# A change to a kernel

A Trainium2 kernel in raw Bass. Each change is traced through the code before it is run; then its result is given, and at the end why.

## The inputs

From the reference program:

~~~python
kernel_name = 'mk_gps_d1_gnn_r32_751fc2'
~~~

The reference program's inputs, by name, type and shape:

~~~text
x: float32 [3125, 256]
src: int32 [50000]
dst: int32 [50000]
edge_weight: float32 [50000]
L0_gnn_weight: float32 [64, 256]
L0_gnn_gamma: float32 [256]
L0_gnn_beta: float32 [256]
L0_mix_ln1_g: float32 [256]
L0_mix_ln1_b: float32 [256]
L0_mix_Wx: float32 [256, 256]
L0_mix_bx: float32 [256]
L0_mix_Wq: float32 [32, 4]
L0_mix_Wk: float32 [32, 4]
L0_mix_Wv: float32 [32, 32]
L0_mix_Wo: float32 [256, 256]
L0_mix_bo: float32 [256]
L0_mix_ln2_g: float32 [256]
L0_mix_ln2_b: float32 [256]
L0_mix_W1: float32 [256, 1024]
L0_mix_b1: float32 [1024]
L0_mix_W2: float32 [1024, 256]
L0_mix_b2: float32 [256]
L0_ffn_W_gat: float32 [256, 16]
L0_ffn_att_src: float32 [4, 4]
L0_ffn_att_dst: float32 [4, 4]
L0_ffn_b_gat: float32 [16]
L0_ffn_ln_gamma: float32 [16]
L0_ffn_ln_beta: float32 [16]
L0_ffn_W1: float32 [4, 256, 512]
L0_ffn_b1: float32 [4, 512]
L0_ffn_W2: float32 [4, 512, 256]
L0_ffn_b2: float32 [4, 256]
L0_ffn_edge_index: int32 [2, 32768]
~~~

## The kernel

This version passes the check below. Parts that the changes do not touch are left out, as marked.

~~~python
from contextlib import ExitStack
import concourse.bass as bass
from concourse import mybir
from concourse.alu_op_type import AluOpType as ALU
ACT = mybir.ActivationFunctionType
AX = mybir.AxisListType
F32, F16, I32, U32 = mybir.dt.float32, mybir.dt.float16, mybir.dt.int32, mybir.dt.uint32
ds = bass.ds
P = 128
N, D = 3125, 256
T = 25
LAST = N - (T - 1) * P
NP = T * P
KT = D // P
EPS = 1e-5
E1, C1 = 50000, 392
FULL1, REST1 = E1 // C1, E1 % C1
CH = 2 * ((P * C1 + T * (2 * P - 1)) // (2 * P))
TURNS = CH // 16
BATCH, BATCH2 = 14, 16
E2, C2 = 32768, 288
BASE, DIGITS = 15, 3
HEADS, DH, KR = 8, 32, 4
QN = HEADS * KR
QKVN = 2 * QN + D
FF = 1024
FM = FF // P
NE, FE = 4, 512
EM = FE // P
GH = 4
ROW2 = 2 * GH + GH * NE
SUMS = GH + GH * NE
PART = 5
PARTS_N = T // PART
GROUPS = T // 4
RING, LEAD = 6, 6
PASS_AT, PREFIX_AT, COLUMNS_AT, STEPS = (None, 0, 216), 10, 32, 176
BUNCH = 8
PIECES = ((0, 48), (48, 96), (96, 144), (144, 192), (192, 240), (240, 272), (272, 288))
ORDER = (2, 3, 4, 0, 1, 5, 6)
HC = C2 // GROUPS
BIG = 1.0e30
ROUND = 12582912.0
LOADS = ["x", "src", "dst", "edge_weight", "L0_gnn_weight", "L0_gnn_gamma", "L0_gnn_beta", "L0_mix_ln1_g",
# ... lines 45 to 48 left out
class Chain:
    def __init__(self, eng, sem):
        self.eng, self.sem, self.n = eng, sem, 0
    def __call__(self, ins):
        ins.then_inc(self.sem, 1)
        self.n = self.n + 1
        self.eng.wait_ge(self.sem, self.n)
    def go(self, ins):
        ins.then_inc(self.sem, 1)
        self.n = self.n + 1
    def join(self):
        self.eng.wait_ge(self.sem, self.n)
    def apart(self, count, at_once, step):
        with self.eng.Fori(0, count // at_once) as i:
            for q in range(at_once):
                step(i * at_once + q).then_inc(self.sem, 1)
        self.n = self.n + count
        self.join()
    def loop(self, count, per, body):
        base = self.n
        with self.eng.Fori(0, count) as i:
            self.n = base + i * per
            body(i)
        self.n = base + count * per
def pass_at(j):
    n = 2 if j >= PASS_AT[2] else 1
    return n, j - PASS_AT[n]
def columns_at(at):
    first = max(0, min(STEPS, at - COLUMNS_AT))
    return range(C2 * first // STEPS, C2 * min(STEPS, max(0, at + 1 - COLUMNS_AT)) // STEPS)
def tiles_in_pairs(eng, work):
    with eng.Fori(0, T // 2) as i:
        work(2 * i, 0)
        work(2 * i + 1, 1)
    work(T - 1, 0)
def tiles_ahead(eng, ahead, work):
    ahead(0, 0)
    with eng.Fori(0, T // 2) as i:
        ahead(2 * i + 1, 1)
        work(2 * i, 0)
        ahead(2 * i + 2, 0)
        work(2 * i + 1, 1)
    work(T - 1, 0)
def tiles_two_ahead(eng, ahead, work):
    ahead(0, 0)
    ahead(1, 1)
    with eng.Fori(0, (T - 3) // 2) as i:
        ahead(2 * i + 2, 0)
        work(2 * i, 0)
        ahead(2 * i + 3, 1)
        work(2 * i + 1, 1)
    ahead(T - 1, 0)
    for t in range(T - 3, T):
        work(t, (t - T + 1) % 2)
def groups_ahead(eng, ahead, work):
    ahead(0, 0, 4)
    for g in range(GROUPS):
        work(g, g % 2, 4, lambda: ahead(g + 1, (g + 1) % 2, 4 if g + 1 < GROUPS else 1))
    work(GROUPS, GROUPS % 2, 1, lambda: None)
def build(nc, A, out):
    with ExitStack() as ctx:
        def sb(name, shape, dt=F32):
            return ctx.enter_context(nc.sbuf_tensor(name, shape, dt))
        def sem(name):
            return ctx.enter_context(nc.semaphore(name))
        X = sb("X", [P, T, D])
        XN = sb("XN", [P, T, D])
        RQ = sb("RQ", [P, 8208])
        RR = sb("RR", [P, 11232])
        RT = sb("RT", [P, 6400])
        def cut(region, start, *shape):
            size = 1
            for s in shape:
                size *= s
            v = region[:, start:start + size]
            if len(shape) == 2:
                return v.rearrange("p (a b) -> p a b", a=shape[0])
            if len(shape) == 3:
                return v.rearrange("p (a b c) -> p a b c", a=shape[0], b=shape[1])
            return v
        xn_flat = XN[:, :, :].rearrange("p t d -> p (t d)")
        onehot = RQ[:, :].bitcast(F16)
        KW = BASE * C2 // 2
# ... lines 132 to 137 left out
        BD = cut(RQ, at, KT, QKVN); at += KT * QKVN
        bxb = cut(RQ, at, KT, P); at += KT * P
        SRC = cut(RQ, at, C1).bitcast(I32); at += C1
        DST = cut(RQ, at, C1).bitcast(I32); at += C1
        WT = cut(RQ, at, C1)
        QKV = cut(RQ, 0, T, QKVN)
        AG = XN[:, :, :]
# ... lines 145 to 149 left out
        counts = RR[:, 0:C1 * T // 2].bitcast(F16)
# ... lines 151 to 155 left out
        which, of_edge, of_chunk = bunches[0], bunches[1:3], bunches[3:5]
# ... lines 157 to 161 left out
        HID = [cut(RR, 2048 + 4096 * b, FM, 512) for b in range(2)]
        SQ = cut(RR, 0, T, D)
        G = cut(RR, 0, C2, ROW2)
# ... lines 165 to 171 left out
        FLG = cut(RR, C2 * (ROW2 + 3 * GH), 2, C2)
# ... lines 173 to 176 left out
        tmp_s = RT[:, 0:13 * C1]
# ... lines 178 to 181 left out
        ROWS = [cut(RT, D * s, D) for s in range(16)]
        SW = [cut(RT, 4096 + P * r, P) for r in range(8)]
        H2T = [cut(RT, 1280 + 1024 * b, KT, 512) for b in range(2)]
        W2s = cut(RT, 3328, FM, D)
        EHID = [cut(RT, 16 * ROW2 + 2048 * b, EM, 512) for b in range(2)]
# ... lines 187 to 189 left out
        iota_f = sb("iota_f", [P, P])
# ... lines 191 to 214 left out
        RS = sb("RS", [P, 2048])
        REC = cut(RS, 0, CH + 16, 4)
# ... lines 217 to 219 left out
        MADD = cut(RS, P, P)
        DG = cut(RS, 3 * P, GH, P)
        HT = cut(RS, 7 * P, T, ROW2)
        DG2 = cut(RS, 7 * P + T * ROW2, GH, P)
        K0, K1, K2 = sb("K0", [P, CH]), sb("K1", [P, CH]), sb("K2", [P, CH])
        K16 = sb("K16", [P, C1], F16)
        KI = sb("KI", [P, C2], I32)
        POSI = sb("POSI", [P, CH], I32)
        VAL = sb("VAL", [P, C2])
        DST_OFF, SRC_OFF = VAL[:, :], KI[:, :].bitcast(F32)
        cnts = sb("cnts", [P, 6, 64])
        blk_i = sb("blk_i", [P, CH // 2], I32)
        DSTS = sb("DSTS", [P, C2])
        SRCSI = sb("SRCSI", [P, C2], I32)
# ... lines 234 to 243 left out
        Y = [y_of(RR, 1600, 4), y_of(RR, 1600 + NE * 4 * D, 4), y_of(RQ, 0, 4), y_of(RQ, NE * 4 * D, 4),
             y_of(xn_flat, 0, 4), y_of(RT, 0, 4), y_of(RT, NE * 4 * D, 1)]
        B = [ctx.enter_context(nc.psum_tensor(f"bank{i}", [P, 512], F32)) for i in range(8)]
        table1 = nc.dram_tensor("table1", [NP, D], F32, kind="Internal").ap()
        recs = nc.dram_tensor("recs", [P * CH, 4], F32, kind="Internal").ap()
        table2 = nc.dram_tensor("table2", [NP, ROW2], F32, kind="Internal").ap()
        corr = nc.dram_tensor("corr", [NP + P, ROW2], F32, kind="Internal").ap()
        sums2 = nc.dram_tensor("sums2", [P * C2, ROW2], F32, kind="Internal").ap()
        y_dram = nc.dram_tensor("y_dram", [NE, NP, D], F32, kind="Internal").ap()
        (consts, padded, padded2, x_in, edges1_in, edges2_in, recs_zeroed, bd_zeroed, weights_in, signs,
         vec_step, stats_ready, root_ready, cnt_ready, pre_ready, pos1_ready, wxt_ready, wxt_out, wc_ready,
         wc_out, hh_ready, xr_ready, tp_done, t_out, proj_done, proj_out, sup_ready, mlp_in, recs_back,
         kmax_in, kmax_out, exp_go, exp_done, kv_done, kv_out, qc_ready, qt_done, qt_out, at_done, at_out,
         n2_ready, tp2_done, t2_out, hp_done, hid_out, op_done, fx_added, bias_added, op_added, perm_ready, perm_used, place_ready, pick_ready, hist_ready, hist_used,
         sorted2_ready, edge_in, idx2_ready, ends_ready, chunks_ready, sw_ready, seg_done,
         seg_added, bn_go, bn_done, act_bn, experts_in, n3_ready, tp3_done, t3_out, h_done, h_out,
         tab2_ready, tab2_out, carry_go, carry_done, esc_go, esc_done, sums_ready, sums_out, head_in, corr_blank, corr_zeroed, corr_ready, corr_out, corr_in, node_go, node_done,
         nodes_in, gate_go, gate_done, ep_done, ehid_out, eo_done, eo_out, gates_ready, gt_done, gt_out, diag_ready, gb_done, gb_added, combined, out_done) = (
            sem(n) for n in (
                "consts padded padded2 x_in edges1_in edges2_in recs_zeroed bd_zeroed weights_in signs "
                "vec_step stats_ready root_ready cnt_ready pre_ready pos1_ready wxt_ready wxt_out wc_ready "
                "wc_out hh_ready xr_ready tp_done t_out proj_done proj_out sup_ready mlp_in recs_back "
                "kmax_in kmax_out exp_go exp_done kv_done kv_out qc_ready qt_done qt_out at_done at_out "
                "n2_ready tp2_done t2_out hp_done hid_out op_done fx_added bias_added op_added perm_ready perm_used place_ready pick_ready hist_ready hist_used "
                "sorted2_ready edge_in idx2_ready ends_ready chunks_ready sw_ready seg_done "
                "seg_added bn_go bn_done act_bn experts_in n3_ready tp3_done t3_out h_done h_out "
# ... lines 270 to 277 left out
        N_CONSTS = 11
# ... lines 279 to 299 left out
        PARTS = ((0, 1, 2, 3), (1, 0, 3, 2), (2, 3, 0, 1), (3, 2, 1, 0))
        MINUS = ((1, 0), (2, 0), (3, 0), (1, 3), (2, 1), (3, 2))
# ... lines 302 to 305 left out
        def load_y(eng, g):
            tiles = 4 if g < GROUPS else 1
            for e in range(NE):
                eng.dma_start(Y[g][:, e, :, :], y_dram[e, g * 512:g * 512 + tiles * P, :].rearrange(
                    "(t p) d -> p t d", p=P)).then_inc(y_in[g], 16)
        block = ctx.enter_context(nc.Block())
        @block.sync
        def _(sp):
            for b in range(2):
                sp.sem_inc(sup_out[b], 16)
            for s in range(4):
                sp.sem_inc(y_out[s], 16)
            sp.wait_ge(padded, 7)
            sp.dma_start(recs.rearrange("(p c) f -> p (c f)", p=P), RT[:, 0:CH * 4]).then_inc(recs_zeroed, 16)
            for name, tile in (("src", SRC), ("dst", DST), ("edge_weight", WT)):
                a = A[name]
                sp.dma_start(tile[0:FULL1, :], a[0:FULL1 * C1].rearrange("(p c) -> p c", c=C1)).then_inc(edges1_in, 16)
                sp.dma_start(tile[FULL1:FULL1 + 1, 0:REST1],
                             a[FULL1 * C1:E1].rearrange("(p c) -> p c", p=1)).then_inc(edges1_in, 16)
            x = A["x"]
            sp.dma_start(X[:, 0:T - 1, :], x[0:(T - 1) * P, :].rearrange("(t p) d -> p t d", p=P)).then_inc(x_in, 16)
            sp.dma_start(X[0:LAST, T - 1, :], x[(T - 1) * P:N, :]).then_inc(x_in, 16)
            sp.wait_ge(padded2, 2)
            p0, c0 = NP // C2, NP % C2
            head = C2 - c0
            full = (E2 - head) // C2
            rest = E2 - head - full * C2
            for r, tile in ((0, SRC2I), (1, DST2I)):
                e = A["L0_ffn_edge_index"][r:r + 1, :]
                sp.dma_start(tile[p0:p0 + 1, c0:C2], e[:, 0:head]).then_inc(edges2_in, 16)
                sp.dma_start(tile[p0 + 1:p0 + 1 + full, :],
                             e[:, head:head + full * C2].rearrange("a (p c) -> (a p) c", c=C2)).then_inc(edges2_in, 16)
                sp.dma_start(tile[p0 + 1 + full:p0 + 2 + full, 0:rest], e[:, E2 - rest:E2]).then_inc(edges2_in, 16)
            def store(t, b):
                sp.wait_ge(sup_ready, t + 1)
                sp.dma_start(table1[ds(t * P, P), :], ring_s[b]).then_inc(sup_out[b], 16)
            tiles_in_pairs(sp, store)
            sp.wait_ge(corr_blank, 2)
# ... lines 344 to 347 left out
            for h in range(2):
                sp.wait_ge(scattered[h], 16 * C1 // 2)
            sp.dma_start(REC[:, 0:CH, :], recs.rearrange("(p c) f -> p c f", p=P)).then_inc(recs_back, 16)
            sp.wait_ge(sorted2_ready, 1)
            sp.dma_start(dedge[1:P, 0:1], DSTS[0:P - 1, C2 - 1:C2]).then_inc(edge_in, 16)
            sp.dma_start(nedge[0:P - 1, 0:1], DSTS[1:P, 0:1]).then_inc(edge_in, 16)
            sp.wait_ge(seg_added, 4 + CH // 2)
            sp.dma_start(EW1, A["L0_ffn_W1"].rearrange("e (k p) n -> p e k n", p=P)).then_inc(experts_in, 16)
            sp.dma_start(EW2, A["L0_ffn_W2"].rearrange("e (k p) n -> p e k n", p=P)).then_inc(experts_in, 16)
# ... lines 357 to 369 left out
            for g in (2, 3, 4):
                load_y(sp, g)
            sp.wait_ge(sums_out, 16 * len(PIECES))
            load_y(sp, 0)
            sp.wait_ge(corr_out, 16)
# ... lines 375 to 381 left out
                                 X[:, 4 * g:4 * g + 4, :]).then_inc(out_done, 16)
                else:
                    sp.dma_start(out[(T - 1) * P:N, :], X[0:LAST, T - 1, :]).then_inc(out_done, 16)
            sp.wait_ge(out_done, 16 * (GROUPS + 1))
        @block.gpsimd
        def _(gp):
            gp.memset(RT[:, 0:CH * 4], 0.0).then_inc(padded, 1)
            gp.memset(SRC, 0).then_inc(padded, 1)
            gp.memset(DST, 0).then_inc(padded, 1)
            gp.memset(WT, 0.0).then_inc(padded, 1)
            gp.memset(X[:, T - 1, :], 0.0).then_inc(padded, 1)
            gp.memset(REC[:, :, :], 0.0).then_inc(padded, 1)
            gp.iota(flat_i[:, :], pattern=[[1, C2]], base=0, channel_multiplier=C2).then_inc(padded, 1)
            gp.iota(iota[:, :], pattern=[[1, 512]], base=0, channel_multiplier=0,
                    allow_small_or_imprecise_dtypes=True).then_inc(consts, 1)
            gp.iota(iota_f[:, :], pattern=[[1, P]], base=0, channel_multiplier=0,
                    allow_small_or_imprecise_dtypes=True).then_inc(consts, 1)
            gp.iota(rowid[:, :], pattern=[[0, 1]], base=0, channel_multiplier=1,
                    allow_small_or_imprecise_dtypes=True).then_inc(consts, 1)
            gp.iota(jrow, pattern=[[2 * P, CH // 2]], base=0, channel_multiplier=0,
                    allow_small_or_imprecise_dtypes=True).then_inc(consts, 1)
            gp.memset(ones[:, :], 1.0).then_inc(consts, 1)
            gp.memset(epsc[:, :], EPS).then_inc(consts, 1)
            gp.memset(dedge[:, :], -1.0).then_inc(consts, 1)
            gp.memset(nedge[:, :], -1.0).then_inc(consts, 1)
            gp.memset(BD, 0.0).then_inc(bd_zeroed, 1)
            gp.memset(blank, 0.0).then_inc(corr_blank, 1)
            gp.wait_ge(corr_blank, 1)
            gp.memset(blank[:, :, 0:GH], -BIG).then_inc(corr_blank, 1)
            gp.memset(hmask[:, :], 1.0).then_inc(consts, 1)
            gp.wait_ge(consts, 9)
            hm = hmask[:, :].rearrange("p (h d) -> p h d", h=HEADS)
            gp.affine_select(out=hm, in_=hm, compare_op=ALU.is_ge, fill=0.0, base=0,
                             pattern=[[-KR, HEADS], [0, DH]], channel_multiplier=1).then_inc(consts, 1)
            gp.wait_ge(consts, 10)
            gp.affine_select(out=hm, in_=hm, compare_op=ALU.is_ge, fill=0.0, base=KR - 1,
                             pattern=[[KR, HEADS], [0, DH]], channel_multiplier=-1).then_inc(consts, 1)
            gp.wait_ge(pos1_ready, 1)
            gp.wait_ge(recs_zeroed, 16)
            at_index = lambda tile, c: bass.IndirectOffsetOnAxis(ap=tile[:, c:c + 1].bitcast(U32), axis=0)
            for c in range(C1):
                h, turn = c // BATCH % 2, c // (2 * BATCH)
                if c % BATCH == 0 and turn:
                    gp.wait_ge(scattered[h], 16 * BATCH * turn)
                gp.indirect_dma_start(recs, at_index(POSI, c), REC[:, c, :], None).then_inc(scattered[h], 16)
            gp.wait_ge(chunks_ready, 1)
            gp.wait_ge(op_done, 8 + T)
            for b in range(2):
                gp.wait_ge(sup_out[b], 16 + 16 * ((T + 1 - b) // 2))
            for j in range(CH):
                if j >= 16:
                    gp.wait_ge(seg_done, j - 15)
                gp.indirect_dma_start(ROWS[j % 16], None, table1, at_index(POSI, j)).then_inc(slot[j % 16], 16)
            gp.wait_ge(tab2_out, 16)
            gp.wait_ge(idx2_ready, 1)
            gp.indirect_dma_start(head, None, table2, at_index(headi, 0)).then_inc(head_in, 16)
            for c in range(C2):
# ... lines 439 to 441 left out
                gp.indirect_dma_start(G[:, c, :], None, table2, at_index(SRCSI, c)).then_inc(rows2_in[h], 16)
            gp.wait_ge(sums_out, 16 * len(PIECES))
            gp.wait_ge(ends_ready, 1)
            for t in range(T):
# ... lines 446 to 450 left out
        def _(act):
# ... lines 452 to 457 left out
            act.sem_inc(eo_out, 2)
            act.wait_ge(bd_zeroed, 1)
            for dst, src in weights:
                act.dma_start(dst, src, allow_slow_non_contiguous=True).then_inc(weights_in, 16)
            def root(k, tile, var):
                act.wait_ge(stats_ready, k)
                act.activation(tile, var, ACT.Sqrt, bias=epsc[:, 0:1], scale=1.0).then_inc(root_ready, 1)
            act.wait_ge(consts, N_CONSTS)
            root(1, rstd[:, :], mv[:, :, 1])
            root(2, rstd2[:, :], mv2[:, :, 1])
            act.wait_ge(wxt_ready, 1)
            for k in range(KT):
                act.activation(WxT[:, k, :], B[k][:, 0:D], ACT.Copy).then_inc(wxt_out, 1)
            act.wait_ge(weights_in, 16 * len(weights))
            def place(t, b):
                act.wait_ge(tp_done, t + 1)
                act.activation(ring_n[b][:, 0:D], XN[:, t, :], ACT.Copy).then_inc(xr_ready, 1)
            def turned(t, b):
                act.wait_ge(tp_done, 2 + t + 1)
                act.wait_ge(proj_done, t + 1)
                act.activation(ring_t[b][:, 0:2, :].rearrange("p k n -> p (k n)"), B[b][:, 0:D], ACT.Copy).then_inc(t_out, 1)
                for k in range(KT):
                    act.activation(ring_t[b][:, 2 + k, :], B[b][:, D + P * k:D + P * k + P], ACT.Identity,
                                   bias=b1[:, k:k + 1], scale=g1[:, k:k + 1]).then_inc(t_out, 1)
# ... lines 482 to 487 left out
            def place_q(t, b):
                act.wait_ge(qt_done, t + 1)
                act.activation(ring_n[b][:, 0:QN], QKV[:, t, 0:QN], ACT.Copy).then_inc(qc_ready, 1)
            def turned_q(t, b):
                act.wait_ge(qt_done, 2 + t + 1)
                act.wait_ge(at_done, t + 1)
                act.activation(ring_t[b][0:QN, 0, :], B[b][0:QN, 0:P], ACT.Copy).then_inc(qt_out, 1)
            tiles_ahead(act, place_q, turned_q)
            root(3, rstd[:, :], mv[:, :, 1])
            def turned2(g, b, tiles):
                act.wait_ge(hp_done, 8 * g + 8)
                for j in range(tiles):
                    act.wait_ge(tp2_done, 2 + 4 * g + j + 1)
                    for k in range(KT):
                        act.activation(H2T[b][:, k, P * j:P * j + P], B[j % 2][:, P * k:P * k + P], ACT.Identity,
                                       bias=b2[:, k:k + 1], scale=g2[:, k:k + 1]).then_inc(t2_out, 1)
            def gelu(g, b, tiles, ahead):
                act.wait_ge(op_done, 4 * g + 4)
                for m in range(FM):
                    act.wait_ge(hp_done, 16 + FM * g + m + 1)
                    act.activation(HID[b][:, m, 0:P * tiles], B[2 + m % 2][:, 0:P * tiles], ACT.Gelu,
                                   bias=fb1[:, m:m + 1], scale=1.0).then_inc(hid_out, 1)
                ahead()
            groups_ahead(act, turned2, gelu)
            act.wait_ge(recs_back, 16)
            act.activation(POSI[:, :], REC[:, 0:CH, 0], ACT.Copy).then_inc(chunks_ready, 1)
            def weigh(j):
                act.wait_ge(pick_ready, j // BUNCH + 1)
                act.activation(SW[j % 8], of_chunk[j // BUNCH % 2][:, :, j % BUNCH], ACT.Copy,
                               scale=REC[:, j:j + 1, 2]).then_inc(sw_ready, 1)
            for j in range(LEAD):
                weigh(j)
# ... lines 520 to 534 left out
            def turned3(t, b):
                act.wait_ge(tp3_done, 2 + t + 1)
                act.wait_ge(h_done, t + 1)
                act.activation(ring_t[b][:, 0:2, :].rearrange("p k n -> p (k n)"), B[b][:, 0:D], ACT.Copy).then_inc(t3_out, 1)
                act.activation(X2T[:, :, ds(t * P, P)], B[b][:, 0:D].rearrange("p (k n) -> p k n", k=KT), ACT.Copy).then_inc(t3_out, 1)
            tiles_in_pairs(act, turned3)
            def gelus(g, e, tiles):
                act.wait_ge(eo_done, (8 * g + 2 * e + 2) if tiles == 4 or e < 2 else 8 * GROUPS + 3 + e)
                for m in range(EM):
                    act.wait_ge(ep_done, 2 + 16 * g + 4 * e + m + 1)
                    act.activation(EHID[e % 2][:, m, 0:P * tiles], B[2 + m % 2][:, 0:P * tiles], ACT.Gelu,
                                   bias=eb1[:, e, m:m + 1], scale=1.0).then_inc(ehid_out, 1)
            def emit(g, e, tiles):
                for h in range(2 if tiles == 4 else 1):
                    n, place, b = (2 * e + h, (2 * e + h) % 4, h) if tiles == 4 else (e, e, e % 2)
                    width = 2 * D if tiles == 4 else D
                    act.wait_ge(eo_done, 4 + 8 * g + n + 1)
                    act.wait_ge(y_out[place], 16 + 32 * g + (16 * (e // 2) if tiles == 4 else 0))
                    act.activation(y_ring[place][:, 0:width], B[4 + b][:, 0:width], ACT.Copy).then_inc(eo_out, 1)
            def moe(g, tiles, between=None):
                gelus(g, 0, tiles)
                for e in range(NE):
                    if e + 1 < NE:
                        gelus(g, e + 1, tiles)
                    emit(g, e, tiles)
                    if between and e == 1:
                        between()
            def piece_out(k):
                first, last = PIECES[k]
                act.wait_ge(sums_ready, k + 1)
                act.dma_start(sums2.rearrange("(p c) f -> p c f", p=P)[:, first:last, :], G[:, first:last, :]).then_inc(sums_out, 16)
            def piece(k):
                act.wait_ge(esc_go, k + 1)
                width = PIECES[k][1] - PIECES[k][0]
                act.activation(drop[:, 0:width, :], drop[:, 0:width, :], ACT.Exp).then_inc(esc_done, 1)
                if k:
                    piece_out(k - 1)
# ... lines 572 to 600 left out
        def _(pe):
# ... lines 602 to 615 left out
            def prefix(k, keys):
                pe.wait_ge(cnt_ready, k)
                mm(B[7][:, 0:keys], tri[:, :], cnts[:, 0, 0:keys], start=True, stop=True)
                mm(B[7][:, 64:64 + keys], ones[:, :], cnts[:, 0, 0:keys], start=True, stop=True).then_inc(pre_ready, 1)
# ... lines 620 to 634 left out
            def turn(t, b):
                pe.wait_ge(hh_ready, t + 1)
                pe.wait_ge(xr_ready, t + 1)
                pe.wait_ge(t_out, 3 * t + 3)
                for k in range(4):
                    last = tr(B[b][:, P * k:P * k + P], ring_n[b][:, P * k:P * k + P], ident[:, :])
                last.then_inc(tp_done, 1)
            def project(t, b):
                pe.wait_ge(t_out, 6 + 3 * t + 3)
                pe.wait_ge(proj_out, t + 1)
                for k in range(KT):
                    mm(B[2 + b][:, 0:D], ring_t[b][:, k, :], WH[:, k, :], start=(k == 0), stop=(k == KT - 1))
                for k in range(KT):
                    last = mm(B[4 + b][:, 0:QKVN], ring_t[b][:, 2 + k, :], Wc[:, k, :], start=(k == 0), stop=(k == KT - 1))
                last.then_inc(proj_done, 1)
# ... lines 650 to 669 left out
            def turn_q(t, b):
                pe.wait_ge(qc_ready, t + 1)
                pe.wait_ge(qt_out, t + 1)
                tr(B[b][0:QN, 0:P], ring_n[b][:, 0:QN], ident[:, :]).then_inc(qt_done, 1)
            def attend(t, b):
                pe.wait_ge(qt_out, 2 + t + 1)
                pe.wait_ge(at_out, t + 1)
                mm(B[2 + b][:, 0:D], ring_t[b][0:QN, 0, :], stat[0:QN, 1, :], start=True, stop=True).then_inc(at_done, 1)
            tiles_ahead(pe, turn_q, attend)
            pe.wait_ge(mlp_in, 32)
            def turn2(g, b, tiles):
                for j in range(tiles):
                    pe.wait_ge(n2_ready, 4 * g + j + 1)
                    pe.wait_ge(t2_out, 8 * g + 2 * j + 2)
                    for k in range(KT):
                        last = tr(B[j % 2][:, P * k:P * k + P], ring_n[j % 2][:, P * k:P * k + P], ident[:, :])
                    last.then_inc(tp2_done, 1)
            def columns(n, some):
                for c in some:
                    pe.wait_ge(perm_ready, n * C2 + c + 1)
                    if n > 0:
                        pe.wait_ge(place_ready, (n - 1) * (C2 // BUNCH) + c // BUNCH + 1)
                    bunch = (c // BUNCH + (n - 1) * (C2 // BUNCH)) % 2
                    by_dst = lhs[c % RING][:, 0:P] if n == 0 else of_dst[bunch][:, :, c % BUNCH]
                    by_src = lhs[c % RING][:, P:2 * P] if n == 0 else of_src[bunch][:, :, c % BUNCH]
                    mm(B[6][:, 0:C2], by_dst, rhs[c % RING], start=(c == 0), stop=(c == C2 - 1), skip_group_check=True)
                    mm(B[7][:, 0:C2], by_src, rhs[c % RING], start=(c == 0), stop=(c == C2 - 1),
                       skip_group_check=True).then_inc(perm_used, 1)
# ... lines 698 to 738 left out
            def turn3(t, b):
                pe.wait_ge(n3_ready, t + 1)
                pe.wait_ge(t3_out, 2 * t + 2)
                for k in range(KT):
                    last = tr(B[b][:, P * k:P * k + P], ring_n[b][:, P * k:P * k + P], ident[:, :])
                last.then_inc(tp3_done, 1)
            def project3(t, b):
                pe.wait_ge(t3_out, 4 + 2 * t + 2)
                pe.wait_ge(h_out, t + 1)
                for k in range(KT):
                    last = mm(B[2 + b][:, 0:GH * NE], ring_t[b][:, k, :], Wg[:, k, :], start=(k == 0), stop=(k == KT - 1))
                last.then_inc(h_done, 1)
# ... lines 751 to 753 left out
            pe.wait_ge(experts_in, 32)
            def histogram(some):
                for j in some:
                    b = j // BUNCH
                    pe.wait_ge(hist_ready, b + 1)
                    mm(B[0][:, 0:T], of_place[b % 2][:, :, j % BUNCH], of_tile[b % 2][:, :, j % BUNCH], start=(j == 0),
                       stop=(j == C2 - 1), skip_group_check=True).then_inc(hist_used, 1)
            def first(g, e, tiles, counting):
                n = P * tiles
                for m in range(EM):
                    pe.wait_ge(ehid_out, 16 * g + 4 * e + m + 1)
                    for k in range(KT):
                        last = mm(B[2 + m % 2][:, 0:n], EW1[:, e, k, P * m:P * m + P],
                                  X2T[:, k, g * 512:g * 512 + n], start=(k == 0), stop=(k == KT - 1))
                    last.then_inc(ep_done, 1)
                    if counting:
                        histogram(range(72 * e + 18 * m, 72 * e + 18 * m + 18))
            def second(g, e, tiles):
                pe.wait_ge(ehid_out, 2 + 16 * g + 4 * e + 4)
                for h in range(2 if tiles == 4 else 1):
                    n, b = (2 * e + h, h) if tiles == 4 else (e, e % 2)
                    pe.wait_ge(eo_out, 8 * g + n + 1)
                    for j in range(2 if tiles == 4 else 1):
                        for k in range(EM):
                            last = mm(B[4 + b][:, D * j:D * j + D], EHID[e % 2][:, k, P * (2 * h + j):P * (2 * h + j) + P],
                                      EW2[:, e, k, :], start=(k == 0), stop=(k == EM - 1))
                    last.then_inc(eo_done, 1)
            def moe(g, tiles, counting=False):
                first(g, 0, tiles, counting)
                for e in range(NE):
                    if e + 1 < NE:
                        first(g, e + 1, tiles, counting)
                    second(g, e, tiles)
# ... lines 787 to 800 left out
            def turn_gates(i):
                g = ORDER[i]
                if i >= 2:
                    pe.wait_ge(gt_out, i - 1)
                for j in range(4 if g < GROUPS else 1):
                    last = tr(B[i % 2][0:NE, P * j:P * j + P], gates[:, 4 * g + j, :], ident[:, :])
                last.then_inc(gt_done, 1)
# ... lines 808 to 825 left out
        def _(ve):
# ... lines 827 to 832 left out
            ve.sem_inc(seg_added, 4)
            ve.sem_inc(h_out, 2)
            ve.wait_ge(consts, N_CONSTS)
            v(ts(ident[:, :], iota_f[:, :], rowid[:, 0:1], None, ALU.is_equal))
            v(ts(tri[:, :], iota_f[:, :], rowid[:, 0:1], None, ALU.is_gt))
            v(ts(low[:, :], iota_f[:, :], rowid[:, 0:1], None, ALU.is_lt))
            ve.wait_ge(padded, 7)
            ts(SRC2I, flat_i[:, :], NP - 1, None, ALU.min).then_inc(padded2, 1)
            ts(DST2I, flat_i[:, :], NP - 1, None, ALU.min).then_inc(padded2, 1)
            def floor_div(o, i, d):
                v(ts(o, i, 1.0 / d, 0.5 / d - 0.5, ALU.mult, ALU.add))
                v(ts(o, o, ROUND, ROUND, ALU.add, ALU.subtract))
            def positions(k, C, keys, at_once, group, tmp, pos):
                v.apart(keys, at_once, lambda i: ts(
                    onehot[:, ds(i * C, C)], K16[:, 0:C], iota_f[:, ds(i, 1)], None, ALU.is_equal))
                oh, cn = onehot[:, 0:keys * C], counts[:, 0:keys * C]
                v(scan(cn, oh, oh, 0.0, ALU.add, ALU.max))
                count, at_end, total, upto, start, shift = (cnts[:, i, 0:keys] for i in range(6))
                v(cp(at_end, cn.rearrange("p (k c) -> p k c", c=C)[:, :, C - 1]))
                v(cp(count[:, 0:1], at_end[:, 0:1]))
                tt(count[:, 1:keys], at_end[:, 1:keys], at_end[:, 0:keys - 1], ALU.subtract).then_inc(cnt_ready, 1)
                ve.wait_ge(pre_ready, k)
                v(cp(total, B[7][:, 64:64 + keys]))
                v(ts(total, total, float(2 * P - 1), None, ALU.add))
                floor_div(total, total, 2 * P)
                v(ts(total, total, float(2 * P), None, ALU.mult))
                v(scan(upto, total, total, 0.0, ALU.add, ALU.max))
                v(tt(start, upto, total, ALU.subtract))
                v(tt(shift, start, B[7][:, 0:keys], ALU.add))
                v(tt(shift, shift, at_end, ALU.subtract))
                v(stt(shift, shift, -1.0, count, ALU.add, ALU.add))
                of_group = tmp[:, group * C:(group + 1) * C]
                v(ve.memset(pos, 0.0))
                def some_keys(i, some=group):
                    for q in range(some):
                        key = i * group + q
                        v.go(stt(tmp[:, q * C:(q + 1) * C], counts[:, ds(key * C, C)], cnts[:, 5, ds(key, 1)],
                                 onehot[:, ds(key * C, C)], ALU.add, ALU.mult))
                    v.join()
                    v(red(of_group, tmp[:, 0:some * C].rearrange("p (q c) -> p c q", c=C), AX.X, ALU.add))
                    v(tt(pos, pos, of_group, ALU.add))
                v.loop(keys // group, group + 2, some_keys)
                some_keys(keys // group, keys % group)
            ve.wait_ge(edges1_in, 96)
            blk, lo = K0[:, 0:C1], K1[:, 0:C1]
            v(cp(lo, SRC))
            floor_div(blk, lo, P)
            v(cp(K16[:, :], blk))
            v(stt(REC[:, 0:C1, 1], blk, -float(P), lo, ALU.mult, ALU.add))
            v(cp(REC[:, 0:C1, 0], DST))
            v(cp(REC[:, 0:C1, 2], WT))
            ve.wait_ge(recs_zeroed, 16)
            pos = K2[:, 0:C1]
            positions(1, C1, T, 5, 12, tmp_s, pos)
            chunk = K0[:, 0:C1]
            floor_div(chunk, pos, P)
            v(stt(K1[:, 0:C1], chunk, -float(P), pos, ALU.mult, ALU.add))
            stt(POSI[:, 0:C1], K1[:, 0:C1], float(CH), chunk, ALU.mult, ALU.add).then_inc(pos1_ready, 1)
            ends_before = K2[0:1, 0:CH // 2]
            v(ts(ends_before, jrow[0:1, :], cnts[0:1, 3, 0:1], None, ALU.is_ge))
            def block_ends(i):
                for q in range(6):
                    v(stt(ends_before, jrow[0:1, :], cnts[0:1, 3, ds(i * 6 + q + 1, 1)], ends_before, ALU.is_ge, ALU.add))
            v.loop((T - 1) // 6, 6, block_ends)
            v(ts(blk_i[0:1, :], ends_before, float(T - 1), None, ALU.min))
            ve.wait_ge(edges2_in, 96)
            v(cp(DSTS[:, :], DST2I))
            v(ts(DST_OFF, DSTS[:, :], -2048.0, None, ALU.add))
            v(cp(SRC_OFF, SRC2I))
            v(ts(SRC_OFF, SRC_OFF, -2048.0, None, ALU.add))
            def statistics(src, m, k):
                v.apart(T, 5, lambda t: ve.bn_stats(st6[:, t, :], src[:, t, :]))
                mean, var = m[:, :, 0], m[:, :, 1]
                v(tt(mean, st6[:, :, 1], st6[:, :, 4], ALU.add))
                v(tt(st6[:, :, 1], st6[:, :, 1], st6[:, :, 4], ALU.subtract))
                v(stt(st6[:, :, 1], st6[:, :, 1], D / 4, st6[:, :, 1], ALU.mult, ALU.mult))
                v(tt(var, st6[:, :, 2], st6[:, :, 5], ALU.add))
                v(tt(var, var, st6[:, :, 1], ALU.add))
                v(ts(var, var, 1.0 / D, None, ALU.mult))
                v(ts(mean, mean, 0.5, None, ALU.mult))
                ve.sem_inc(stats_ready, 1)
            def reciprocal(k, r):
                ve.wait_ge(root_ready, k)
                v(ve.reciprocal(r, r))
            ve.wait_ge(x_in, 32)
            statistics(X, mv, 1)
            reciprocal(1, rstd[:, :])
# ... lines 920 to 922 left out
            reciprocal(2, rstd2[:, :])
            ve.wait_ge(weights_in, 16 * len(weights))
            for r, c in MINUS:
                w = WH[64 * (r % 2):64 * (r % 2) + 64, r // 2, 64 * c:64 * c + 64]
# ... lines 927 to 935 left out
            def center(t, b):
                ve.wait_ge(tp_done, t + 1)
                ts(ring_n[b][:, D:2 * D], XN[:, t, :], mv2[:, t, 0:1], rstd2[:, ds(t, 1)],
                   ALU.subtract, ALU.mult).then_inc(hh_ready, 1)
            def projected(t, b):
                ve.wait_ge(proj_done, 2 + t + 1)
                ve.wait_ge(sup_out[b], (t - b) * 8 + 16)
                cp(ring_s[b], B[2 + b][:, 0:D]).then_inc(sup_ready, 1)
                tt(QKV[:, t, :], B[4 + b][:, 0:QKVN], bc[:, :], ALU.add).then_inc(proj_out, 1)
# ... lines 945 to 958 left out
            v(cp(small[:, 32:32 + QN], B[7][:, 128:128 + QN]))
            tt(kk, kk, small[:, 32:32 + QN].unsqueeze(1).to_broadcast([P, T, QN]), ALU.subtract).then_inc(exp_go, 1)
            q4 = q.rearrange("p t (h r) -> p t h r", r=KR)
            K0q = K0[:, 0:T * HEADS].rearrange("p (t h) -> p t h", t=T)
            v(red(K0q, q4, AX.X, ALU.max))
            tt(q4, q4, K0q.unsqueeze(3).to_broadcast([P, T, HEADS, KR]), ALU.subtract).then_inc(exp_go, 1)
            ve.wait_ge(exp_done, 2)
            v(red(K0q, q4, AX.X, ALU.add))
# ... lines 967 to 970 left out
            v(ve.reciprocal(small[0:QN, 128:129], B[0][0:QN, 0:1]))
            stt(stat[0:QN, 0, :], B[6][0:QN, 0:D], small[0:QN, 128:129], hmask[:, :], ALU.mult, ALU.mult).then_inc(kv_out, 1)
            ve.wait_ge(kv_done, 2)
            cp(small[:, 96:96 + 2 * QN], B[4][:, 0:2 * QN]).then_inc(kv_out, 1)
            ve.wait_ge(kv_done, 3)
            cp(stat[0:QN, 1, :], B[5][0:QN, 0:D]).then_inc(kv_out, 1)
            def attended(t, b):
                ve.wait_ge(at_done, 2 + t + 1)
                tt(XN[:, t, :], XN[:, t, :], B[2 + b][:, 0:D], ALU.add).then_inc(at_out, 1)
# ... lines 980 to 983 left out
            def center2(g, b, tiles):
                for j in range(tiles):
                    t = 4 * g + j
                    ve.wait_ge(tp2_done, t + 1)
                    ts(ring_n[j % 2][:, 0:D], XN[:, t, :], mv[:, t, 0:1], rstd[:, ds(t, 1)],
                       ALU.subtract, ALU.mult).then_inc(n2_ready, 1)
            def digits(n):
                hi, q2, digit = K0[:, 0:C2], K2[:, 0:C2], K16[:, 0:C2]
# ... lines 992 to 1016 left out
                tt(count[:, :, 1:BASE // 3], at_end[:, :, 1:BASE // 3], at_end[:, :, 0:BASE // 3 - 1],
                   ALU.subtract).then_inc(cnt_ready, 1)
                yield
            def ranks(n):
                ve.wait_ge(pre_ready, 2 + n)
                count, at_end, total, upto, start, shift = (cnts[:, i, 0:BASE] for i in range(6))
                v(cp(total, B[7][:, 64:64 + BASE]))
# ... lines 1024 to 1054 left out
                if n > 0:
                    v.go(cp(place16, K0[:, 0:C2]))
                    v.go(cp(dst16, DST_OFF))
                    v(cp(src16, SRC_OFF))
            def move(n, some):
                for c in some:
                    ve.wait_ge(perm_used, n * C2 + c + 1)
                    ts(lhs[c % RING][:, 0:P], iota[:, 0:P], K0[:, c:c + 1], DST_OFF[:, c:c + 1], ALU.is_equal, ALU.mult)
                    ts(lhs[c % RING][:, P:2 * P], iota[:, 0:P], K0[:, c:c + 1], SRC_OFF[:, c:c + 1], ALU.is_equal, ALU.mult)
                    ts(rhs[c % RING], iota[:, 0:C2], K1[:, c:c + 1], None, ALU.is_equal).then_inc(perm_ready, 1)
            def moved(n):
                ve.wait_ge(perm_used, RING + (n + 1) * C2)
                v(cp(DST_OFF, B[6][:, 0:C2]))
                v(cp(SRC_OFF, B[7][:, 0:C2]))
                v(ts(DSTS[:, :], DST_OFF, 2048.0, None, ALU.add))
            def at_once(steps):
                for _ in steps:
                    pass
# ... lines 1073 to 1096 left out
            def pick(b):
                if b >= 2:
                    ve.wait_ge(sw_ready, BUNCH * (b - 1))
                tt(of_chunk[b % 2], which, lo16[:, BUNCH * b:BUNCH * b + BUNCH].unsqueeze(1).to_broadcast([P, P, BUNCH]),
                   ALU.is_equal).then_inc(pick_ready, 1)
            def choose(n, b):
                e = (n - 1) * (C2 // BUNCH) + b
                some = slice(BUNCH * b, BUNCH * b + BUNCH)
                over = lambda row: row[:, some].unsqueeze(1).to_broadcast([P, P, BUNCH])
                v(tt(of_edge[e % 2], which, over(place16), ALU.is_equal))
                if b >= 2 or n == 2:
                    ve.wait_ge(perm_used, RING + n * C2 + BUNCH * (b - 1))
                v.go(tt(of_dst[e % 2], of_edge[e % 2], over(dst16), ALU.mult))
                tt(of_src[e % 2], of_edge[e % 2], over(src16), ALU.mult).then_inc(place_ready, 1)
            def spread(n, c):
                ve.wait_ge(perm_used, n * C2 + c + 1)
                ts(rhs[c % RING], iota[:, 0:C2], K1[:, c:c + 1], None, ALU.is_equal).then_inc(perm_ready, 1)
            def add(pair, at_block):
                ve.wait_ge(seg_done, 2 * pair + 2)
                ve.wait_ge(seg_added, pair + 4)
                place = AG[:, ds(at_block, 1), :].rearrange("p a d -> p (a d)")
                tt(place, place, B[pair % 4][:, 0:D], ALU.add).then_inc(seg_added, 1)
# ... lines 1119 to 1176 left out
            def center3(t, b):
                ve.wait_ge(tp3_done, t + 1)
                ts(ring_n[b][:, 0:D], X[:, t, :], mv[:, t, 0:1], rstd[:, ds(t, 1)],
                   ALU.subtract, ALU.mult).then_inc(n3_ready, 1)
            def h_read(t, b):
                ve.wait_ge(h_done, 2 + t + 1)
                cp(HT[:, t, 2 * GH:ROW2], B[2 + b][:, 0:GH * NE]).then_inc(h_out, 1)
# ... lines 1184 to 1273 left out
            def edge_rows(diag, edge):
                for h in range(GH):
                    v.go(ts(diag[:, h, :], ident[:, :], edge[:, h:h + 1], None, ALU.mult))
                v.join()
                ve.sem_inc(carry_go, 1)
# ... lines 1279 to 1367 left out
def kernel(**inputs):
# ... lines 1369 to 1373 left out
    for name in LOADS:
        a = np.ascontiguousarray(inputs[name])
        arrays[f"in_{name}"] = a
        args[name] = nc.dram_tensor(f"in_{name}", a.shape, mybir.dt.from_np(a.dtype), kind="ExternalInput").ap()
    out = nc.dram_tensor("out_0", (N, D), F32, kind="ExternalOutput").ap()
# ... lines 1379 to 1382 left out
~~~

## The check

Each version is built for the chip and then run in the instruction-level simulator with its race detector on. The run must end, and the outputs must be finite and agree with the reference within bounds. A version can fail by a data race, a semaphore race, a deadlock, NaN or inf, wrong values, a read of memory that it has not written, or a refusal by the build. The simulator fills memory that was never written with NaN and refuses most reads of bytes that still belong to an earlier tile. The race detector takes semaphore waits and drains, with what follows from them, as order. Queue order serves between TensorE's matmuls and transposes, except in the row-tile case below; on another engine it does not order a compute instruction's write after an earlier compute instruction's read, whatever the distance. It also counts as data races, when nothing orders them, two engines on one PSUM bank and 32-partition quadrant, reads included; two matmuls from different row tiles of one tiling mode into one bank and quadrant; and two Pool instructions in which different Q7 cores both read or both write the same 16 partitions, the cores being counted from each operand's start partition. A wait on an engine's compute instruction covers its earlier compute instructions. Most reads of SBUF or PSUM bytes last written under another tensor's name are refused, padding included.

## Change 1, to the kernel above

~~~diff
--- before.py
+++ after.py
@@ -18,6 +18,7 @@
 CH = 2 * ((P * C1 + T * (2 * P - 1)) // (2 * P))
 TURNS = CH // 16
 BATCH, BATCH2 = 14, 16
+STARTS = ((0, 8 * BATCH), (8 * BATCH, C1))
 E2, C2 = 32768, 288
 BASE, DIGITS = 15, 3
 HEADS, DH, KR = 8, 32, 4
@@ -250,7 +251,7 @@
         corr = nc.dram_tensor("corr", [NP + P, ROW2], F32, kind="Internal").ap()
         sums2 = nc.dram_tensor("sums2", [P * C2, ROW2], F32, kind="Internal").ap()
         y_dram = nc.dram_tensor("y_dram", [NE, NP, D], F32, kind="Internal").ap()
-        (consts, padded, padded2, x_in, edges1_in, edges2_in, recs_zeroed, bd_zeroed, weights_in, signs,
+        (consts, padded, padded2, x_in, src_padded, src_in, dst_in, weight_in, recs_filled, edges2_in, recs_zeroed, bd_zeroed, weights_in, signs,
          vec_step, stats_ready, root_ready, cnt_ready, pre_ready, pos1_ready, wxt_ready, wxt_out, wc_ready,
          wc_out, hh_ready, xr_ready, tp_done, t_out, proj_done, proj_out, sup_ready, mlp_in, recs_back,
          kmax_in, kmax_out, exp_go, exp_done, kv_done, kv_out, qc_ready, qt_done, qt_out, at_done, at_out,
@@ -260,7 +261,7 @@
          tab2_ready, tab2_out, carry_go, carry_done, esc_go, esc_done, sums_ready, sums_out, head_in, corr_blank, corr_zeroed, corr_ready, corr_out, corr_in, node_go, node_done,
          nodes_in, gate_go, gate_done, ep_done, ehid_out, eo_done, eo_out, gates_ready, gt_done, gt_out, diag_ready, gb_done, gb_added, combined, out_done) = (
             sem(n) for n in (
-                "consts padded padded2 x_in edges1_in edges2_in recs_zeroed bd_zeroed weights_in signs "
+                "consts padded padded2 x_in src_padded src_in dst_in weight_in recs_filled edges2_in recs_zeroed bd_zeroed weights_in signs "
                 "vec_step stats_ready root_ready cnt_ready pre_ready pos1_ready wxt_ready wxt_out wc_ready "
                 "wc_out hh_ready xr_ready tp_done t_out proj_done proj_out sup_ready mlp_in recs_back "
                 "kmax_in kmax_out exp_go exp_done kv_done kv_out qc_ready qt_done qt_out at_done at_out "
@@ -315,13 +316,16 @@
                 sp.sem_inc(sup_out[b], 16)
             for s in range(4):
                 sp.sem_inc(y_out[s], 16)
-            sp.wait_ge(padded, 7)
+            sp.wait_ge(src_padded, 1)
+            for name, tile, landed in (("src", SRC, src_in), ("dst", DST, dst_in), ("edge_weight", WT, weight_in)):
+                if name == "dst":
+                    sp.wait_ge(padded, 6)
+                a = A[name]
+                for first, last in ((0, 112), (112, FULL1)):
+                    sp.dma_start(tile[first:last, :], a[first * C1:last * C1].rearrange("(p c) -> p c", c=C1)).then_inc(landed, 16)
+                sp.dma_start(tile[FULL1:FULL1 + 1, 0:REST1],
+                             a[FULL1 * C1:E1].rearrange("(p c) -> p c", p=1)).then_inc(landed, 16)
             sp.dma_start(recs.rearrange("(p c) f -> p (c f)", p=P), RT[:, 0:CH * 4]).then_inc(recs_zeroed, 16)
-            for name, tile in (("src", SRC), ("dst", DST), ("edge_weight", WT)):
-                a = A[name]
-                sp.dma_start(tile[0:FULL1, :], a[0:FULL1 * C1].rearrange("(p c) -> p c", c=C1)).then_inc(edges1_in, 16)
-                sp.dma_start(tile[FULL1:FULL1 + 1, 0:REST1],
-                             a[FULL1 * C1:E1].rearrange("(p c) -> p c", p=1)).then_inc(edges1_in, 16)
             x = A["x"]
             sp.dma_start(X[:, 0:T - 1, :], x[0:(T - 1) * P, :].rearrange("(t p) d -> p t d", p=P)).then_inc(x_in, 16)
             sp.dma_start(X[0:LAST, T - 1, :], x[(T - 1) * P:N, :]).then_inc(x_in, 16)
@@ -385,10 +389,10 @@
             sp.wait_ge(out_done, 16 * (GROUPS + 1))
         @block.gpsimd
         def _(gp):
-            gp.memset(RT[:, 0:CH * 4], 0.0).then_inc(padded, 1)
-            gp.memset(SRC, 0).then_inc(padded, 1)
+            gp.memset(SRC, 0).then_inc(src_padded, 1)
             gp.memset(DST, 0).then_inc(padded, 1)
             gp.memset(WT, 0.0).then_inc(padded, 1)
+            gp.memset(RT[:, 0:CH * 4], 0.0).then_inc(padded, 1)
             gp.memset(X[:, T - 1, :], 0.0).then_inc(padded, 1)
             gp.memset(REC[:, :, :], 0.0).then_inc(padded, 1)
             gp.iota(flat_i[:, :], pattern=[[1, C2]], base=0, channel_multiplier=C2).then_inc(padded, 1)
@@ -416,11 +420,19 @@
             gp.wait_ge(consts, 10)
             gp.affine_select(out=hm, in_=hm, compare_op=ALU.is_ge, fill=0.0, base=KR - 1,
                              pattern=[[KR, HEADS], [0, DH]], channel_multiplier=-1).then_inc(consts, 1)
-            gp.wait_ge(pos1_ready, 1)
+            gp.wait_ge(padded, 6)
+            gp.wait_ge(dst_in, 48)
+            gp.tensor_copy(REC[:, 0:C1, 0], DST).then_inc(recs_filled, 1)
+            gp.wait_ge(weight_in, 48)
+            gp.tensor_copy(REC[:, 0:C1, 2], WT).then_inc(recs_filled, 1)
             gp.wait_ge(recs_zeroed, 16)
+            gp.wait_ge(recs_filled, 2)
             at_index = lambda tile, c: bass.IndirectOffsetOnAxis(ap=tile[:, c:c + 1].bitcast(U32), axis=0)
             for c in range(C1):
                 h, turn = c // BATCH % 2, c // (2 * BATCH)
+                for piece, (first, last) in enumerate(STARTS):
+                    if c == first:
+                        gp.wait_ge(pos1_ready, piece + 1)
                 if c % BATCH == 0 and turn:
                     gp.wait_ge(scattered[h], 16 * BATCH * turn)
                 gp.indirect_dma_start(recs, at_index(POSI, c), REC[:, c, :], None).then_inc(scattered[h], 16)
@@ -836,58 +848,59 @@
             v(ts(ident[:, :], iota_f[:, :], rowid[:, 0:1], None, ALU.is_equal))
             v(ts(tri[:, :], iota_f[:, :], rowid[:, 0:1], None, ALU.is_gt))
             v(ts(low[:, :], iota_f[:, :], rowid[:, 0:1], None, ALU.is_lt))
-            ve.wait_ge(padded, 7)
+            ve.wait_ge(padded, 6)
             ts(SRC2I, flat_i[:, :], NP - 1, None, ALU.min).then_inc(padded2, 1)
             ts(DST2I, flat_i[:, :], NP - 1, None, ALU.min).then_inc(padded2, 1)
             def floor_div(o, i, d):
                 v(ts(o, i, 1.0 / d, 0.5 / d - 0.5, ALU.mult, ALU.add))
                 v(ts(o, o, ROUND, ROUND, ALU.add, ALU.subtract))
-            def positions(k, C, keys, at_once, group, tmp, pos):
-                v.apart(keys, at_once, lambda i: ts(
-                    onehot[:, ds(i * C, C)], K16[:, 0:C], iota_f[:, ds(i, 1)], None, ALU.is_equal))
-                oh, cn = onehot[:, 0:keys * C], counts[:, 0:keys * C]
-                v(scan(cn, oh, oh, 0.0, ALU.add, ALU.max))
-                count, at_end, total, upto, start, shift = (cnts[:, i, 0:keys] for i in range(6))
-                v(cp(at_end, cn.rearrange("p (k c) -> p k c", c=C)[:, :, C - 1]))
-                v(cp(count[:, 0:1], at_end[:, 0:1]))
-                tt(count[:, 1:keys], at_end[:, 1:keys], at_end[:, 0:keys - 1], ALU.subtract).then_inc(cnt_ready, 1)
-                ve.wait_ge(pre_ready, k)
-                v(cp(total, B[7][:, 64:64 + keys]))
-                v(ts(total, total, float(2 * P - 1), None, ALU.add))
-                floor_div(total, total, 2 * P)
-                v(ts(total, total, float(2 * P), None, ALU.mult))
-                v(scan(upto, total, total, 0.0, ALU.add, ALU.max))
-                v(tt(start, upto, total, ALU.subtract))
-                v(tt(shift, start, B[7][:, 0:keys], ALU.add))
-                v(tt(shift, shift, at_end, ALU.subtract))
-                v(stt(shift, shift, -1.0, count, ALU.add, ALU.add))
-                of_group = tmp[:, group * C:(group + 1) * C]
-                v(ve.memset(pos, 0.0))
-                def some_keys(i, some=group):
-                    for q in range(some):
-                        key = i * group + q
-                        v.go(stt(tmp[:, q * C:(q + 1) * C], counts[:, ds(key * C, C)], cnts[:, 5, ds(key, 1)],
-                                 onehot[:, ds(key * C, C)], ALU.add, ALU.mult))
-                    v.join()
-                    v(red(of_group, tmp[:, 0:some * C].rearrange("p (q c) -> p c q", c=C), AX.X, ALU.add))
-                    v(tt(pos, pos, of_group, ALU.add))
-                v.loop(keys // group, group + 2, some_keys)
-                some_keys(keys // group, keys % group)
-            ve.wait_ge(edges1_in, 96)
-            blk, lo = K0[:, 0:C1], K1[:, 0:C1]
+            ve.wait_ge(src_in, 48)
+            lo, blk, pos = K1[:, 0:C1], K0[:, 0:C1], K2[:, 0:C1]
+            count, at_end, total, upto, start, shift = (cnts[:, i, 0:T] for i in range(6))
             v(cp(lo, SRC))
             floor_div(blk, lo, P)
             v(cp(K16[:, :], blk))
+            for key in range(T):
+                v.go(ts(onehot[:, key * C1:(key + 1) * C1], K16[:, :], float(key), 0.0, ALU.is_equal, ALU.add, accum_out=count[:, key:key + 1]))
+            v.join()
+            ve.sem_inc(cnt_ready, 1)
             v(stt(REC[:, 0:C1, 1], blk, -float(P), lo, ALU.mult, ALU.add))
-            v(cp(REC[:, 0:C1, 0], DST))
-            v(cp(REC[:, 0:C1, 2], WT))
+            v.go(scan(at_end, count, count, 0.0, ALU.add, ALU.max))
+            v(scan(counts[:, 0:T * C1], onehot[:, 0:T * C1], onehot[:, 0:T * C1], 0.0, ALU.add, ALU.max))
+            ve.wait_ge(pre_ready, 1)
+            v(ts(total, B[7][:, 64:64 + T], float(2 * P - 1), None, ALU.add))
+            floor_div(total, total, 2 * P)
+            v(ts(total, total, float(2 * P), None, ALU.mult))
+            v(scan(upto, total, total, 0.0, ALU.add, ALU.max))
+            v(tt(start, upto, total, ALU.subtract))
+            v(tt(shift, start, B[7][:, 0:T], ALU.add))
+            v(tt(shift, shift, at_end, ALU.subtract))
+            v(stt(shift, shift, -1.0, count, ALU.add, ALU.add))
             ve.wait_ge(recs_zeroed, 16)
-            pos = K2[:, 0:C1]
-            positions(1, C1, T, 5, 12, tmp_s, pos)
-            chunk = K0[:, 0:C1]
-            floor_div(chunk, pos, P)
-            v(stt(K1[:, 0:C1], chunk, -float(P), pos, ALU.mult, ALU.add))
-            stt(POSI[:, 0:C1], K1[:, 0:C1], float(CH), chunk, ALU.mult, ALU.add).then_inc(pos1_ready, 1)
+            for first, last in STARTS:
+                w = last - first
+                here = slice(first, last)
+                found = tmp_s[:, 0:13 * w].rearrange("p (k c) -> p k c", c=w)
+                for keys in (range(13), range(13, T)):
+                    for q, key in enumerate(keys):
+                        of = slice(key * C1 + first, key * C1 + last)
+                        v.go(stt(found[:, q, :], counts[:, of], shift[:, key:key + 1], onehot[:, of], ALU.add, ALU.mult))
+                    v.join()
+                    left = len(keys)
+                    while left > 1:
+                        keep = (left + 1) // 2
+                        v(tt(found[:, 0:left - keep, :], found[:, 0:left - keep, :], found[:, keep:left, :], ALU.add))
+                        left = keep
+                    if keys[0] == 0:
+                        v(cp(pos[:, here], found[:, 0, :]))
+                    else:
+                        v(tt(pos[:, here], pos[:, here], found[:, 0, :], ALU.add))
+                chunk = blk[:, here]
+                floor_div(chunk, pos[:, here], P)
+                v(stt(lo[:, here], chunk, -float(P), pos[:, here], ALU.mult, ALU.add))
+                v(stt(POSI[:, here], lo[:, here], float(CH), chunk, ALU.mult, ALU.add))
+                ve.sem_inc(pos1_ready, 1)
+            ve.wait_ge(recs_filled, 2)
             ends_before = K2[0:1, 0:CH // 2]
             v(ts(ends_before, jrow[0:1, :], cnts[0:1, 3, 0:1], None, ALU.is_ge))
             def block_ends(i):
~~~

### Trace

1. Hunks in order.
 - `STARTS = ((0, 112), (112, 392))`.
 - Semaphores: `edges1_in` goes; `src_padded src_in dst_in weight_in recs_filled` come, in the tuple and in the name string.
 - SP: SRC loads after `src_padded`; DST, WT, the zeroing of `recs` and `x` after `padded` 6; three DMAs per edge array.
 - Pool memsets: SRC first, on `src_padded`; RT moved after WT.
 - Pool: fills REC columns 0 and 2 from DST and WT; the scatter waits on `pos1_ready` in two pieces.
 - Vector: `positions` goes; counts by `accum_out`, a scan on counts, tree sums in `tmp_s`, POSI in two pieces, then a wait on `recs_filled`.

2. Semaphore names. The tuple reads `x_in, src_padded, src_in, dst_in, weight_in, recs_filled, edges2_in`, and the string has the same words in the same order. About four more names in all stay under the 256 on the core, of which some are reserved; the printed list is a little over a hundred plus the slots. No printed line still names `edges1_in`.

3. Does `padded` still reach its waits? Increments now come from DST, WT, RT, X, REC and the `flat_i` iota: six. SP, Vector and Pool wait for 6. The printed waits of SP and Vector changed from 7; Pool's is new. Six is the full count, so each wait covers every member.

4. SP loads. E1 = 50000, C1 = 392, so FULL1 = 127 and REST1 = 216. The pieces are rows 0..112, 112..127 and row 127 with 216 columns: 127*392 + 216 = 50000. Three DMAs at 16 give 48 per semaphore, and every wait is for 48, the full total. SRC's memset is ordered by `src_padded`; DST and WT by `padded` 6, which is met inside the loop at "dst". The zeroing of `recs` and the `x` loads follow that wait in SP's order, so RT and X memsets precede them.

5. Deadlock? Pool issues all padded memsets before any new wait. It then waits `dst_in` and `weight_in`, which need SP, which needs only `src_padded` and `padded`. It fills REC, then waits `recs_zeroed`, also SP. Vector needs `src_in`, `pre_ready` (TensorE on `cnt_ready`) and `recs_zeroed` before it posts `pos1_ready`; none needs the scatter. Vector's `recs_filled` wait comes after its posts, and Pool's increments come before its `pos1_ready` wait. No cycle.

6. Pool copies. `gp.tensor_copy(REC[:, 0:C1, 0], DST)` has SBUF operands only, int32 to fp32, all starting at partition 0. The Trainium skill (GPSIMD engine) warns that successive Pool instructions are not a barrier between Q7 cores; here REC's memset is separated by `gp.wait_ge(padded, 6)`, and each core's partitions are the same in both. The scatter waits `recs_filled` 2, so Pool's own columns have landed before a DMA reads them. Vector writes column 1, a disjoint stride, after its own `padded` 6 wait.

7. DST and WT used to be read by Vector before `onehot` was written over RQ. Is there now an overlap between `onehot` and a Pool read still pending? `onehot` uses 25*392 = 9800 fp16, words 0..4900 of RQ. The start `at` is in omitted lines. BD is zeroed by Pool and loaded by the Activation queue with no order against `onehot` in the passing version, and holds weights used later, so it must lie outside those words. It sits at `at`, followed by bxb (256 words), SRC, DST and WT, so `at` >= 4900 and SRC >= 4900 + 640 + 256 = 5796; WT ends near 6972, inside 8208. The reads are clear of `onehot`. Later writes of QKV (8000 words of RQ) come after Vector's `ve.wait_ge(recs_filled, 2)`.

8. Counts. `lo`, `blk` and K16 are each chained with a wait. Then 25 calls write disjoint `onehot` slices and disjoint `count` columns; `v.join()` waits for all, and `sem_inc(cnt_ready, 1)` follows. The value is (K16 == key) reduced by add, a count up to 392 in fp32. Is `accum_out` accepted by `ts`? The alias is in omitted lines, so it cannot be read; the accumulator form exists for the engine and its destination is fp32, so no low-precision sum arises there.

9. Is `at_end` the same quantity? Formerly the last column per key of a scan over all keys: a cumulative count. Now scan(count, count, add, max) gives max(state + count, count), the same cumulative sum. It is issued with `go`, and the following `v(scan(counts...))` waits for a later value, covering both. `shift` = start + prefix - at_end - 1 + count is unchanged. The read of B[7] in `ts(total, ...)` follows `pre_ready` 1, attached to the second matmul; a wait on it covers the first. It has one PSUM input; so does the `tt` for `shift`.

10. Does `tmp_s` clash with the RT zero source? CH = 2*(56551 // 256) = 440, so words 0..1760 feed the `recs` zeroing. Vector waits `recs_zeroed` 16 before the first `found` write. Sizes: w = 112 gives 1456 words, w = 280 gives 3640, inside 5096.

11. Tree sums. Left 13: keep 7, rows 0..6 add 7..13; then 7: keep 4, 0..3 add 4..7; 4 to 2; 2 to 1. Left 12: 6, 3, then keep 2 with row 0 += row 2, then 1. Every row is counted once. Output coincides exactly with the first input, and the second is disjoint. Each level is chained. `pos` is copied for keys 0..12 and added for 13..24, so the dropped memset is replaced by a write before the first read. The next `go` batch rewrites `found` only after that chained read.

12. Does writing K0/K1 in the second piece harm anything? The REC column 1 read of `blk` and `lo` was waited before. Columns 112..392 of K0, K1 and POSI are disjoint from 0..112.

13. Scatter against POSI. Pool waits `pos1_ready` 1 at c = 0 and 2 at c = 112 (h = 0, turn 4). DMAs for c < 112 read POSI columns below 112, while Vector writes 112 and up. Each post follows a chained wait on the POSI write. Only Vector increments the semaphore, in order, so neither wait is ambiguous. The `scattered` batching and SP's final 16*196 are unchanged. Column 1 of REC precedes the first post, so the record is complete.

14. Later overwrites. `recs_back` writes REC after all `scattered` counts, which follow Pool's fills and Vector's column. K2 is reused by `ends_before` after chained reads. The edges2 loads need `padded2`, whose two writes follow Vector's `padded` 6.

15. Weighing. The riskiest new access is Pool reading DST and WT while Vector writes `onehot` in the same region; the BD placement closes the overlap and `recs_filled` orders the later reuse. What stays open is the unseen `ts` alias with `accum_out`, and any unseen wait on `padded` 7. No fault follows from the printed lines, so the forecast is a pass.

Verdict before the run: it passes the check (chance of passing: 84 in 100).

### Result

The version passed the check. It also gave the right result on a Trainium2 chip.

## Why change 1 passed

A near version failed with a data race:

~~~text
RaceCondition: Single-core race (core 0)
WRITE(RQ) without proper synchronization with prior op READ(RQ) which is Pool instruction #27, but this WRITE is only synchronized with Pool instructions through #26.
Prior Instruction I-293 :  PL TensorCopy wait:S[dst_in]>=48 out=[dt.float32@RS_set:[[2048, 128], [4, 392]]] in=[dt.int32@RQ_set+7212:[[8208, 128], [1, 392]]]  update:S[recs_filled]++1
Current Instruction I-14193 : DVE TensorTensor out=[dt.float32@RQ_set+7040:[[8208, 128], [1, 320]]] in=[dt.float32@bank4_set:[[512, 128], [1, 320]], dt.float32@bc_set:[[320, 128], [1, 320]]] op=AluOpType.add  update:S[proj_out]++1
~~~

From that version to this one:

~~~diff
--- before.py
+++ after.py
@@ -901,4 +901,5 @@
                 v(stt(POSI[:, here], lo[:, here], float(CH), chunk, ALU.mult, ALU.add))
                 ve.sem_inc(pos1_ready, 1)
+            ve.wait_ge(recs_filled, 2)
             ends_before = K2[0:1, 0:CH // 2]
             v(ts(ends_before, jrow[0:1, :], cnts[0:1, 3, 0:1], None, ALU.is_ge))
~~~

The likeliest break is the tail of RQ. `DST` and `WT` are read there by Pool, in `gp.tensor_copy(REC[:, 0:C1, 0], DST)` and its `WT` twin. Vector later overwrites the same words through `QKV = cut(RQ, 0, T, QKVN)`, which spans 25*320 = 8000 words.

The message puts the `DST` read at RQ+7212, words 7212 to 7604. The write at RQ+7040 is `QKV` tile 22, words 7040 to 7360, so 148 words are shared. By the cuts, `WT` follows at 7604 to 7996, under tiles 23 and 24; that pair is not named in the message.

In the kernel before the change, Vector read these tiles itself, in `v(cp(REC[:, 0:C1, 0], DST))`, and `v` waited for each copy. Moving the copies to Pool removed that order. `pos1_ready` orders Vector before Pool's scatter, not Pool's copies before Vector. The near version lacked only `ve.wait_ge(recs_filled, 2)`; the message says its write was synchronized with Pool only through #26, while the read is #27. Two increments, one per copy, make 2 the full count.

The deciding rule, a write needs a wait covering another engine's earlier read, is in the message; the Trainium skill's overview page likewise calls unsynchronised access by parallel engines a real hazard. The near version on a chip: not run.

The trace in hindsight. Step 7 decided it: QKV's 8000 words are written after `ve.wait_ge(recs_filled, 2)`.

One number there is false: "WT ends near 6972". The step built it from the lower bound 4900. The message's `DST` offset 7212 gives `SRC` at 6820, `WT` at 7604 and its end at 7996. The conclusion stands, since `onehot` ends at word 4900.

Step 7's placement of BD leaned on left-out lines (132 to 137, and the weights list); the offsets now confirm its disjointness. Its "no order against `onehot`" holds for BD's load only: Pool's BD memset comes before the last `consts` increments, for which Vector waits in `ve.wait_ge(consts, N_CONSTS)`. Step 8 left the `ts` alias with `accum_out` open, and step 15 an unseen wait on `padded` 7; the pass settles both, and the chip run shows that the accumulator form gives the right result there.

To carry over. When a copy out of a reused SBUF region moves from one engine to another, find the next writer of those bytes and check that it waits for the new reader, since the old reader's own wait has gone.
